# A change to a kernel

A Trainium2 kernel in Tile. Each change is traced through the code before it is run; then its result is given, and at the end why.

## The inputs

From the reference program:

~~~python
kernel_name = 'mk_recurrent_d2_jaxref_r8_9585d6'
~~~

The reference program's inputs, by name, type and shape:

~~~text
L0_attn_x: float32 [4, 512, 128]
L0_attn_Wq: float32 [128, 1024]
L0_attn_Wk: float32 [128, 1024]
L0_attn_Wv: float32 [128, 1024]
L0_attn_Wo: float32 [1024, 128]
L0_attn_betas: float32 [1, 16, 1, 64]
L0_attn_memory0: float32 [1, 16, 64, 64]
L0_attn_z0: float32 [1, 16, 1, 64]
L0_ffn_Wr: float32 [128, 8]
L0_ffn_Wg: float32 [8, 128, 64]
L0_ffn_Wu: float32 [8, 128, 64]
L0_ffn_Wd: float32 [8, 64, 128]
L0_ffn_Sg: float32 [128, 128]
L0_ffn_Su: float32 [128, 128]
L0_ffn_Sd: float32 [128, 128]
L0_ffn_expert_bias: float32 [8]
L1_attn_Wq: float32 [128, 128]
L1_attn_bq: float32 [128]
L1_attn_Wk: float32 [128, 128]
L1_attn_bk: float32 [128]
L1_attn_Wv: float32 [128, 128]
L1_attn_bv: float32 [128]
L1_attn_Wo: float32 [128, 128]
L1_attn_bo: float32 [128]
L1_attn_phase_modulators: float32 [16, 16]
L1_attn_interference_weights: float32 [16]
L1_ffn_wg1: float32 [128, 32]
L1_ffn_bg1: float32 [32]
L1_ffn_wg2: float32 [32, 8]
L1_ffn_w_in: float32 [8, 128, 256]
L1_ffn_w_out: float32 [8, 256, 128]
~~~

## The kernel

This version passes the check below. Parts that the changes do not touch are left out, as marked.

~~~python
import math
from contextlib import ExitStack
from types import SimpleNamespace
import numpy as np
import concourse.bass as bass
import concourse.tile as tile
from concourse import bass_isa, mybir
from concourse.masks import make_identity
from concourse._compat import with_exitstack
F32 = mybir.dt.float32
I32 = mybir.dt.int32
BF16 = mybir.dt.bfloat16
# ... lines 13 to 17 left out
P = 128
B, S, D = 4, 512, 128
# ... lines 20 to 27 left out
ROOM = 64
H1, D1, WL = 16, 8, 16
WC = 8
# ... lines 31 to 39 left out
HALF = 64
# ... lines 41 to 60 left out
class Kernel:
# ... lines 62 to 66 left out
    def load_first(self, pool, pool_attn, crossed=False):
# ... lines 68 to 100 left out
        be = i["L0_attn_betas"][0, :, 0].rearrange("(hp a p) v -> a p hp v", a=2, p=2)
        self.gate = pool_attn.tile([P, 4, 2, DK], F32, name="gate")
        for p in range(2):
            for a in range(2):
                for x in range(2):
                    rows, cols = (a, slice(x, 4, 2))
                    if crossed:
                        rows, cols = (a + x) % 2, slice(2 * a, 2 * a + 2)
# ... lines 109 to 112 left out
    def load_memory(self, pool):
# ... lines 114 to 119 left out
        for p in range(2):
            half = slice(p * 64, p * 64 + 64)
# ... lines 122 to 128 left out
    def load_memory_any(self, pool):
# ... lines 130 to 133 left out
        for p in range(2):
            half = slice(p * 64, p * 64 + 64)
# ... lines 136 to 140 left out
        for p in range(2):
            half = self.mask[p * 64 : p * 64 + 64, :]
# ... lines 143 to 166 left out
    def load_second(self, pool, aside):
# ... lines 168 to 192 left out
        self.wo_rep = pool.tile([P, 4, D], F32, name="wo_rep")
        nc.gpsimd.memset(self.wo_rep, 0.0)
        wo = i["L1_attn_Wo"].rearrange("(q u d) f -> q d u f", u=4, q=4)
        for q in range(4):
            for o in range(2):
                rows = slice(o * 64 + q * WL, o * 64 + (q + 1) * WL)
# ... lines 199 to 238 left out
    def norm_scale(self, mv, rstd, tiles, root=True):
# ... lines 240 to 252 left out
    def mm1(self, *args, **kw):
        return self.pin(self.nc.tensor.matmul(*args, **kw))
    def act1(self, *args, **kw):
        return self.pin(self.nc.scalar.activation(*args, **kw))
    def vec1(self, ins):
        return self.pin(ins)
    def pool1(self, ins):
        return self.pin(ins)
    def wide(self, name):
        bufs = 4 if self.four else 3
# ... lines 263 to 267 left out
    def dma1(self, out, in_):
        return self.pin(self.nc.sync.dma_start(out=out, in_=in_))
# ... lines 270 to 273 left out
        for at in range(0, 96, 32):
# ... lines 275 to 289 left out
    def norm_ffn0(self, layer, aside=None):
# ... lines 291 to 295 left out
        ) as psum:
# ... lines 297 to 315 left out
            def sums(b):
                self.norm_sums(pool, mv, layer, range(b * 4, b * 4 + 4))
# ... lines 318 to 362 left out
                at = pool.tile([P, 4, 2, NE], F32, name=name("at", b), tag="at", bufs=2)
# ... lines 364 to 452 left out
    def attn0(self, xnT, g0, stack, between):
# ... lines 454 to 533 left out
        def last(n):
# ... lines 535 to 600 left out
        def attend(n):
# ... lines 602 to 614 left out
            sums = both[:, 0]
# ... lines 616 to 630 left out
        def output(h):
# ... lines 632 to 639 left out
            two = slice(h * 2, h * 2 + 2)
# ... lines 641 to 711 left out
    def begin_ffn1(self, pool, psum, layer, rooms=False):
# ... lines 713 to 718 left out
        xnT, acc, xn, hid, out = {}, {}, {}, {}, {}
        parts, picked, place, ids, rows, sent, got, marks = ({} for _ in range(8))
# ... lines 721 to 727 left out
            before = pool.tile([P, P], BF16, name="before")
# ... lines 729 to 753 left out
        def sums(b):
            self.norm_sums(pool, mv, layer, range(b * 4, b * 4 + 4))
        def roots(first, end):
            self.norm_root(mv, rstd, slice(first * 4, end * 4))
        def scale(first, end, root=True):
# ... lines 759 to 769 left out
        def split(b):
            rest = parts[b]
# ... lines 772 to 808 left out
            at = pool.tile([P, 4, 2, NE], F32, name=name("at", b), tag="at", bufs=2)
# ... lines 810 to 874 left out
        def send(b, k):
            if k == 0:
# ... lines 877 to 879 left out
                rows[b] = self.rooms.tile([NE * 4 * ROOM, D], F32, name=name("rows", b))
# ... lines 881 to 913 left out
        def fetch(b, at, n=1):
# ... lines 915 to 937 left out
    def ffn1(self, first, between, begun=False):
# ... lines 939 to 944 left out
        for at, (b, e) in enumerate(steps):
# ... lines 946 to 956 left out
    def gate1(self, pool, acc, name):
        t = pool.tile([P, 4, D], F32, name=f"th{name}", tag="pr1", bufs=2)
        self.act1(t, acc, AF.Tanh, scale=0.5)
        self.pool1(self.nc.gpsimd.tensor_scalar(t, t, 0.5, 0.5, ALU.mult, ALU.add))
        self.pool1(self.nc.gpsimd.tensor_mul(acc, acc, t))
# ... lines 962 to 977 left out
    def heads1(self, pool, keep):
        nc = self.nc
        of = {}
# ... lines 981 to 1001 left out
        for k, (a, c) in enumerate((
# ... lines 1003 to 1009 left out
    def mixing1(self, pool, keep, psum):
# ... lines 1011 to 1015 left out
        of = self.heads1(pool, keep)
        self.to_den = keep.tile([P, 2, 4, 4, WL], F32, name="to_den")
        self.to_mix = keep.tile([P, 2, 2, 4, 32], F32, name="to_mix")
        nc.gpsimd.memset(self.to_mix, 0.0)
# ... lines 1020 to 1033 left out
        rows = pool.tile([n, WL, H1], F32, name="rows")
        tmp = pool.tile([n, WL, H1], F32, name="rows_t")
        self.vec1(v.tensor_scalar(rows, self.pm[:n], row, 1.0 / math.pi, ALU.mult, ALU.mult))
        yield
        cols = pool.tile([P, 2, n], F32, name="cols")
        tmpc = pool.tile([P, 2, n], F32, name="cols_t")
        self.vec1(v.tensor_tensor(cols, bc(self.pm_hw, 2, n), bc(col, 1, 2), ALU.mult))
        yield
        self.vec1(v.tensor_scalar_mul(cols, cols, 1.0 / math.pi))
        yield
        for turns, t in ((rows, tmp), (cols, tmpc)):
# ... lines 1045 to 1048 left out
        for out, t in ((rows, tmp), (cols, tmpc)):
# ... lines 1050 to 1062 left out
        ps = psum.tile([P, 2, WL * H1], F32, name="ownp", tag="t")
        for x in range(2):
            self.mm1(
                ps[:, x], lhsT=own[:, x].rearrange("k q r -> k (q r)"),
                rhs=rows.rearrange("k w h -> k (w h)"), start=True, stop=True,
            )
        for x in range(2):
            self.vec1(v.tensor_tensor(
                self.to_den[:, x].rearrange("p u q w -> p w u q"),
# ... lines 1072 to 1076 left out
        self.vec1(v.tensor_tensor(prod, bc(cw, 2, 2), bc(cols, 1, 6), ALU.mult))
# ... lines 1078 to 1086 left out
        for x in range(2):
            for j in range(3):
                nc.gpsimd.tensor_copy(
                    self.to_mix[:, x, :, :, 9 * j : 9 * j + D1], bc(ch[:, 3 * x + j], 3, D1)
                )
        self.act1(self.gate, self.gate, AF.Tanh, scale=0.5)
    def begin1(self):
        nc, keep = self.nc, self.keep1
        self.bounds = keep.tile([P, 2 * B * H1 + 2], F32, name="bounds")
# ... lines 1096 to 1107 left out
        self.first1, self.second1 = (
            [keep.tile([P, 4, S], F32, name=f"{w}{mm}") for mm in range(2)]
            for w in ("first", "second")
        )
        self.third1 = keep.tile([P, 4, S], F32, name="third")
        self.now1, self.banks1, self.inv1, self.prod1 = {}, {}, {}, {}
    def prepare1(self, b, xnT, psum, tag):
        nc, pool, toks = self.nc, self.a1q, xnT[b]
        strip, own, lin, ones = self.sets1[b % 2]
        norms = self.bounds[:, 0 : 2 * B * H1].rearrange("p (a b h) -> p a b h", a=2, b=B)
# ... lines 1118 to 1120 left out
        def spare(what):
            return pool.tile([P, S], F32, name=f"{what}{b}", tag="left", bufs=2)
# ... lines 1123 to 1128 left out
        def tokens(w):
            def pe():
                ps = psum.tile([P, 4, D], F32, name=f"pt{w}{b}", tag=tag[0], bufs=tag[1])
                for k in range(4):
                    self.mm1(
                        ps[:, k, :], lhsT=toks[:, k, :], rhs=self.wt[w],
                        start=True, stop=True,
                    )
                return ps
# ... lines 1138 to 1142 left out
            def rest(ps):
                if w == "v":
                    biased(own[:, :, :, 0:D1], ps)
                    return
                if w == "q":
                    t = spare("tokq").rearrange("p (n d) -> p n d", d=D1)
                    biased(t.rearrange("p (h k) d -> p k h d", k=4), ps)
                    self.pool1(nc.gpsimd.tensor_mul(t, t, t))
                    now["squares" + w] = t
                    return
                twice = pool.tile([P, 4 * H1, 2 * D1], F32, name=f"tok{w}{b}", tag="tok")
                t = twice[:, :, 0:D1]
                biased(t.rearrange("p (h k) d -> p k h d", k=4), ps)
                eng, pin = (nc.gpsimd, self.pool1) if b < 2 else (nc.vector, self.vec1)
                pin(eng.tensor_copy(twice[:, :, D1 : 2 * D1], t))
                def quads(at):
                    pin(eng.tensor_tensor(
                        feat[:, :, at : at + 4], bc(t, 2, 4), moved(twice, SECOND[at], 2, 4),
                        ALU.mult,
                    ))
                now["squares" + w], now["twice_k"] = feat[:, :, 0], twice
                now["quads"] = quads
                quads(0)
                if b < 2:
                    quads(4)
            return pe, rest
        def quads():
            return (lambda: None), (lambda _: now["quads"](4))
        def sizes(w):
            def rest(_):
                size = pool.tile([P, H1, 4], F32, name=f"size{w}{b}", tag="size")
                self.vec1(nc.vector.tensor_reduce(
                    size.rearrange("p h k -> p (h k)"), now["squares" + w], AX.X, ALU.add
                ))
                self.vec1(nc.vector.tensor_reduce(
                    norms[:, int(w == "k"), b], size, AX.X, ALU.max
                ))
            return (lambda: None), rest
        def project(w):
            def pe():
                ps = psum.tile([P, S], F32, name=f"pj{w}{b}", tag=tag[0], bufs=tag[1])
                self.mm1(ps, lhsT=self.wt[w], rhs=toks, start=True, stop=True)
                return ps
            def evict(ps):
                t = pool.tile([P, S], F32, name=f"{w}T{b}", tag=f"{w}T")
                self.act1(t, ps, AF.Identity, bias=self.b1[w])
                return t
            def rest(t):
                if w == "q":
                    now["once"] = self.a1d.tile(
                        [4, D1, 4, S], F32, name=f"qe{b}", tag="qe"
                    )
                    now["table"] = self.a1d.tile(
                        [4, TABLE, 2, 4, S], F32, name=f"qf{b}", tag="qf"
                    )
                    now["rows"] = t
                    if b == 0:
                        for m in range(4):
                            table(m)[1](None)
                dram = now["parts" + w] = self.a1d.tile(
                    [P, 2, 4, S], BF16, name=f"{w}d{b}", tag=f"{w}d"
                )
                left = spare("left" + w)
                for k in range(3):
                    part = pool.tile([P, S], BF16, name=f"part{w}{b}_{k}", tag=f"part{k}")
                    self.pool1(nc.gpsimd.tensor_copy(part, t))
                    if k < 2:
                        self.pool1(nc.gpsimd.tensor_sub(left, t, part))
                        t = left
                    for x, at, end, step in STAND[w][k]:
                        n = len(range(at, end, step))
                        self.dma1(dram[:, x, at:end:step], bc(part, 1, n))
            return pe, rest, evict
        def table(m):
            def rest(_):
                src = now["rows"][m * 32 : m * 32 + 32]
                dst = [now["once"][m]]
                for a in range(2):
                    for at in (1 - a, 1 - a + D1):
                        dst.append(now["table"][m, at : at + D1, a])
                for d in dst:
                    self.dma1(d.rearrange("d r s -> r d s"), src)
            return (lambda: None), rest
        def cubes(m):
            def rest(_):
                n = 16
                quads = feat[:, m * n : (m + 1) * n]
                first, second = (
                    self.feat3[:, :, x * HALF : (x + 1) * HALF].rearrange(
                        "p n (j d) -> p n j d", d=D1
                    ) for x in range(2)
                )
                twice = now["twice_k"][:, m * n : (m + 1) * n]
                v = nc.vector
                self.vec1(v.tensor_tensor(
                    first, bc(twice[:, :, 0:D1], 2, 8), quads, ALU.mult
                ))
                at = THIRD[0]
                self.vec1(v.tensor_copy(second[:, :, 0], twice[:, :, at : at + D1]))
                for j in range(1, 8, 2):
                    at = THIRD[j]
                    if j == 1:
                        self.vec1(v.tensor_tensor(
                            second[:, :, j], twice[:, :, at : at + D1], quads[:, :, j], ALU.mult
                        ))
                        continue
                    self.vec1(v.tensor_tensor(
                        second[:, :, j - 1 : j + 1], moved(twice, THIRD[j - 1], -2, 2),
                        quads[:, :, j - 1 : j + 1], ALU.mult,
                    ))
            return (lambda: None), rest
        def forms(m):
            def pe():
                ps = psum.tile([P, 3 * HALF + 1], F32, name=f"pl{b}_{m}", tag=tag[0], bufs=tag[1])
                for part in range(2):
                    for k in range(4):
                        for r in range(4):
                            h = m * 4 + r
                            at, src = (0, self.feat[:, h, k]) if part == 0 else (
                                HALF, self.feat3[:, r * 4 + k]
                            )
                            self.mm1(
                                ps[r * 32 : r * 32 + 32, at : at + src.shape[-1]],
                                lhsT=self.window1(b, k, h, 0), rhs=src,
                                start=(k == 0), stop=(k == 3),
                            )
                return ps
# ... lines 1270 to 1279 left out
        def turned(mm):
            def pe():
                ps = psum.tile([P, 3, P], F32, name=f"pf{b}_{mm}", tag=tag[0], bufs=tag[1])
                for o in range(2):
                    t = now["forms", 2 * mm + o].rearrange("p (x n) -> p x n", x=3)
                    for x in range(3):
                        self.mm1(
                            ps[o * HALF : (o + 1) * HALF, x], lhsT=t[:, x], rhs=self.ident,
                            start=True, stop=True,
                        )
                return ps
            def rest(ps):
                ps = ps.rearrange("p x (r c) -> p x r c", r=4)[..., 0 : D1 + 1]
                to, count = lin[:, :, mm], self.count
                for x, slot, factor in (
                    (0, 1, SCALE1**2), (1, 0, count[:, 0:1]), (2, 0, count[:, 1:2]),
                    (2, 2, count[:, 2:3]),
                ):
                    self.vec1(nc.vector.tensor_scalar(
                        to[:, x, :, 9 * slot : 9 * slot + 9], ps[:, x], factor, None, ALU.mult
                    ))
            return pe, rest
# ... lines 1302 to 1318 left out
    def operands1(self, b, m):
        nc, now = self.nc, self.now1[b]
        for w in ("k", "q"):
            src = now["parts" + w].rearrange("(m u h d) x i s -> m u (h d x i) s", m=4, u=2, h=2)[m]
            t = self.a1q.tile([P, 2, S], BF16, name=f"{w}_{b}_{m}", tag=f"{w}s", bufs=3)
            self.dma1(t, src.rearrange("u p s -> p u s"))
            now[w, m] = t
    def window1(self, b, k, h, slot):
        at = VALUES + (k * H1 + h) * STRIP - 9 * slot
        return self.now1[b]["strip"][:, at : at + 32]
    def loaded1(self, b, mm, what):
        now = self.now1[b]
        if what == "first":
            src = now["once"].rearrange("m d r s -> (m d) (r s)")[mm * 16 : mm * 16 + 16]
            self.dma1(self.first1[mm].rearrange("p r s -> p (r s)"), bc(src, 1, 8))
            return
        src, row, full = now["table"], 4 * S, 8 * S
        head = TABLE * full
        for o in range(2):
            half = slice(o * HALF, (o + 1) * HALF)
            def load(dst, at, inner):
                self.dma1(dst.rearrange("p r s -> p (r s)"), bass.AP(
# ... lines 1341 to 1344 left out
            if what == "second":
                load(self.second1[mm][half], SECOND[0], [2 * full, 4])
# ... lines 1347 to 1351 left out
    def quads1(self, b, mm, half):
        two = slice(2 * half, 2 * half + 2)
        t = self.second1[mm][:, two]
        self.vec1(self.nc.vector.tensor_mul(t, t, self.first1[mm][:, two]))
    def cubes1(self, b, mm, x, half):
        v, two = self.nc.vector, slice(2 * half, 2 * half + 2)
        quads, first, third = (
            t[:, two] for t in (self.second1[mm], self.first1[mm], self.third1)
# ... lines 1360 to 1366 left out
    def bank1(self, b, mm):
        now, psum = self.now1[b], self.a1p
        def pe():
            out = [
                psum.tile([P, S], F32, name=f"b1_{b}_{mm}_{o}", tag="mix", bufs=2)
                for o in range(2)
            ]
            for x, src in enumerate((self.second1[mm], self.first1[mm], self.third1)):
                for r in range(4):
                    for o in range(2):
                        rows = slice(o * HALF, (o + 1) * HALF)
                        self.mm1(
                            out[o][r * 32 : r * 32 + 32], lhsT=now["lin"][rows, x, mm, r],
                            rhs=src[rows, r], start=(x == 0), stop=(x == 2),
                        )
            return out
        def evict(out):
            for o, ps in enumerate(out):
                t = self.a1.tile([P, S], F32, name=f"bank1_{b}_{mm}_{o}", tag="bank1", bufs=2)
                self.act1(t, ps, AF.Copy)
                self.banks1[b, 2 * mm + o, 1] = t
        return pe, (lambda _: None), evict
    def sums1(self, b, mm):
        psum = self.a1p
        def pe():
            ps = psum.tile([P, S], F32, name=f"den{b}_{mm}", tag="mix", bufs=2)
            for x in range(2):
                for o in range(2):
                    m = 2 * mm + o
                    self.mm1(
                        ps[o * 64 : o * 64 + 64],
                        lhsT=self.to_den[:, x, m].rearrange("p q w -> p (q w)"),
                        rhs=self.banks1[b, m, x], start=(x == 0), stop=(x == 1),
                    )
            return ps
        def rest(ps):
# ... lines 1403 to 1408 stand in the diff
    def quotients1(self, b, mm, x):
        psum = self.a1p
        def pe():
            out = []
            for o in range(2):
                ps = psum.tile([P, S], F32, name=f"mix{b}_{mm}_{x}_{o}", tag="mix", bufs=2)
                rows = slice(o * 64, o * 64 + 64)
                self.mm1(
                    ps, lhsT=self.to_mix[rows, x, mm].rearrange("p q r -> p (q r)"),
                    rhs=self.inv1[b, mm][rows], start=True, stop=True,
                )
                out.append(ps)
            return out
        def rest(out):
            for o in range(2):
                m = 2 * mm + o
                t = self.a1.tile([P, S], F32, name=f"pr{b}_{m}_{x}", tag=f"pr{x}", bufs=4 - 2 * x)
                self.vec1(self.nc.vector.tensor_mul(t, self.banks1[b, m, x], out[o]))
                if x == 0:
                    self.prod1[b, m] = t
                else:
                    self.pool1(
                        self.nc.gpsimd.tensor_add(self.prod1[b, m], self.prod1[b, m], t)
                    )
        return pe, rest
    def output1(self, b, g1):
        nc, psum = self.nc, self.a1p
        def pe():
            po = psum.tile([P, 4, D], F32, name=f"po1_{b}", tag="mix", bufs=2)
            for k in range(4):
                for m in range(4):
                    self.mm1(
                        po[:, k, :], lhsT=self.prod1[b, m][:, k * P : (k + 1) * P],
                        rhs=self.wo_rep[:, m], start=(m == 0), stop=(m == 3),
                    )
            return po
        def rest(po):
            y = self.a1.tile([P, 4, D], F32, name=f"y{b}", tag="pr1", bufs=2)
            self.vec1(nc.vector.tensor_tensor(y, po, bc(self.b1["o"], 1, 4), ALU.add))
            self.pool1(nc.gpsimd.tensor_mul(y, y, g1[b]))
            self.pool1(nc.gpsimd.tensor_add(y, y, self.x[:, b * 4 : b * 4 + 4, :]))
            for k in range(4):
                self.dma1(self.tiles_of(self.out, b * 4 + k), y[:, k])
        return pe, rest
    def large1(self, flag):
        nc, pool, bounds, nb = self.nc, self.a1, self.bounds, 2 * B * H1
        v = nc.vector
        every = pool.tile([P, nb + 2], F32, name="every", bufs=1)
        def first():
# ... lines 1458 to 1461 left out
            self.pool1(nc.gpsimd.partition_all_reduce(every, bounds, P, bass_isa.ReduceOp.max))
        def second():
            big = pool.tile([P, B * H1], F32, name="big", bufs=1)
            self.vec1(v.tensor_mul(big, every[:, 0 : B * H1], every[:, B * H1 : nb]))
            most = pool.tile([P, 1], F32, name="most")
            self.vec1(v.tensor_reduce(most, big, AX.X, ALU.max))
            large = pool.tile([P, 1], F32, name="large")
            self.vec1(v.tensor_reduce(large, every[:, 0 : B * H1], AX.X, ALU.max))
            bad = pool.tile([P, 4], F32, name="bad")
            for k, (value, limit) in enumerate((
                (most, (LIMIT / SCALE1) ** 2), (every[:, nb : nb + 1], SUM_MAX),
                (every[:, nb + 1 : nb + 2], 1.0 / SUM_MIN), (large, BIG),
            )):
                self.vec1(v.tensor_scalar(bad[:, k : k + 1], value, limit, None, ALU.is_gt))
            self.vec1(v.tensor_reduce(most, bad, AX.X, ALU.max))
            self.vec1(v.tensor_copy(flag, most))
        return first, second
    def end1(self, b, g1):
        nc, pool, psum = self.nc, self.a1, self.a1p
        v = nc.vector
        y = pool.tile([P, 4, D], F32, name="ye", tag="pr1", bufs=2)
# ... lines 1483 to 1548 stand in the diff
        out = [
            psum.tile([P, 2, S], F32, name=f"s{i}_{pair}", tag=tag, bufs=bufs)
            for pair in range(2)
        ]
        for r in range(4):
            rows = slice(r % 2 * HALF, r % 2 * HALF + HALF)
            self.mm1(
                out[r // 2][:, r % 2], lhsT=now["k", m][rows, r // 2, k * P : (k + 1) * P],
                rhs=now["q", m][rows, r // 2], start=True, stop=True,
            )
        return out
    def function1(self, i, f, src, place=None):
        out = []
        for pair in range(2):
            if place is not None:
                t = place[:, 2 * pair : 2 * pair + 2]
            else:
                t = self.a1.tile([P, 2, S], F32, name=f"e{f}_{i}_{pair}", tag=f"e{f}", bufs=4)
            if f == 0:
                self.act1(t, src[pair], AF.Exp, scale=SCALE1 * A)
            elif i and pair and i % 16 in RELIEVED[i // 16 == B - 1]:
# ... lines 1570 to 1574 left out
    def opening1(self, psum, tag, bufs):
        e0 = self.function1(0, 0, self.scores1(0, psum, tag, bufs), self.third1)
        self.e1 = [e0, self.function1(0, 1, e0, self.first1[1])]
# ... lines 1578 to 1580 left out
    def attn1(self, xnT, g1, rest):
        nc, tc = self.nc, self.tc
        flag = self.late.tile([P, 1], I32, name="flag")
        with tc.tile_pool(name="a1", bufs=2) as self.a1, tc.tile_pool(
            name="a1p", bufs=1, space=PSUM
        ) as self.a1p:
            pool, psum = self.a1, self.a1p
# ... lines 1588 to 1591 left out
            def over_keys(i, f, ex):
                b, m, k = i // 16, i // 4 % 4, i % 4
                if k == 0 and f == 0:
                    accs[b, m] = psum.tile([P, S], F32, name=f"acc{b}_{m}", tag="acc", bufs=2)
                for r in range(4):
                    self.mm1(
                        accs[b, m][r * 32 : r * 32 + 32],
                        lhsT=self.window1(b, k, m * 4 + r, f + 1),
                        rhs=ex[r // 2][:, r % 2],
                        start=(k == 0 and f == 0), stop=(k == 3 and f == 1),
                    )
            def bank0(b, m):
                t = pool.tile([P, S], F32, name=f"bank0_{b}_{m}", tag="bank0", bufs=3)
                self.vec1(nc.vector.tensor_scalar(
                    t, accs.pop((b, m)), self.now1[b]["ones"][:, m : m + 1], None, ALU.add
                ))
                self.banks1[b, m, 0] = t
# ... lines 1609 to 1621 stand in the diff
            n = B * 16
            first, second, ahead = self.e1
            loads, quads, cubes = {}, {}, {}
            def put(table, at, *what):
                table.setdefault(at, []).append(what)
            for fb in range(B):
                at = fb * 16
                for mm, load, two, other, three, four in (
                    (0, -5, (-1, 0), 1, (0, 2), (4, 6)) if fb else (0, 0, (1, 2), 1, (3, 4), (6, 7)),
                    (1, 1 if fb else 2, (7, 9), 9, (9, 10), (11, 12 if fb == B - 1 else 13)),
                ):
                    for what in ("first", "second"):
                        put(loads, at + load, fb, mm, what)
                    put(loads, at + other, fb, mm, "third")
                    for half in range(2):
                        put(quads, at + two[half], fb, mm, half)
                        put(cubes, at + three[half], fb, mm, 0, half)
                        put(cubes, at + four[half], fb, mm, 1, half)
            waiting, late = [], []
            large = self.large1(flag)
            for i in range(n):
                b, t = i // 16, i % 16
                for f, *args in rest.get(i, []):
                    f(*args)
                if t == 12:
                    self.gate1(pool, g1[b], b)
                if t % 4 == 2:
                    m = t // 4 + (3 if i == 2 else 2)
                    if i != 6 and b + m // 4 < B:
                        self.operands1(b + m // 4, m % 4)
                for which in loads.get(i, []):
                    self.loaded1(*which)
                nxt = i + 1 < n
                for f, e in enumerate((first, second)):
                    over_keys(i, f, e)
                if nxt:
                    e0 = function(i + 1, 0, ahead) if i else ahead
                if i + 2 < n:
                    ahead = scores(i + 2)
                ready = evicted(waiting)
                chunks = [mixing(b, t)] + [
                    x for fb, at in ((b + 1, t), (b + 2, t - 16)) if fb < B
                    for x in self.prepared1(fb, xnT, psum, ("mix", 2)).get(at, [])
                ]
# ... lines 1666 to 1671 stand in the diff
                if t % 4 == 0 and i:
                    bank0((i - 4) // 16, (i - 4) // 4 % 4)
                if nxt:
                    first, second = e0, function(i + 1, 1, e0)
                for which in quads.get(i, []):
                    self.quads1(*which)
                for which in cubes.get(i, []):
                    self.cubes1(*which)
            evicted(waiting)
            bank0(B - 1, 3)
            self.end1(B - 1, g1)
        return flag
    def attn0_any(self, xnT, g0):
        nc, tc = self.nc, self.tc
        with tc.tile_pool(name="a0c", bufs=2) as pool, tc.tile_pool(
            name="a0cp", bufs=2, space=PSUM
        ) as psum:
# ... lines 1689 to 1695 left out
            for b in range(B):
                mz = self.mz0
                for g in range(2):
# ... lines 1699 to 1706 left out
                    cols = attT.rearrange("v s h (r c) -> v (s h r) c", c=16)
                    for p in range(2):
                        n, half = b * 4 + g * 2 + p, slice(p * 64, p * 64 + 64)
                        po = psum.tile([P, D], F32, name=f"po{n}", tag="proj")
                        for c in range(16):
                            nc.tensor.matmul(
                                po, lhsT=cols[half, :, c], rhs=self.wo[half, c, :],
                                start=(c == 0), stop=(c == 15),
                            )
                        sg = pool.tile([P, D], F32, name=f"sg{n}", tag="sg")
                        nc.vector.tensor_mul(sg, po, g0[b][:, g * 2 + p, :])
                        nc.vector.tensor_add(self.x[:, n, :], self.x[:, n, :], sg)
    def project0_any(self, pool, psum, xnT, b, g):
        nc = self.nc
        outs = []
        for wi, w in enumerate(self.wqkv):
# ... lines 1723 to 1746 left out
    def segment0_any(self, pool, psum, name, s, qT, kT, vT, sqT, attT, mz, vone, last):
        nc = self.nc
        halves = [slice(0, 64), slice(64, 128)]
# ... lines 1750 to 1756 left out
        pr = pool.tile([P, 8, 64], F32, name=f"pr{name}", tag="pr")
        nc.vector.scalar_tensor_tensor(
            pr, sc, 1.0 / math.sqrt(DK), bc(self.mask, 1, 8), ALU.mult, ALU.add
        )
        nmx = pool.tile([P, 8], F32, name=f"nmx{name}", tag="nmx")
        nc.vector.tensor_reduce(nmx, pr, AX.X, ALU.max, negate=True)
        nc.vector.tensor_add(pr, pr, bc(nmx, 2, 64))
        nc.scalar.activation(pr, pr, AF.Exp)
        den = pool.tile([P, 8], F32, name=f"den{name}", tag="den")
        nc.vector.tensor_reduce(den, pr, AX.X, ALU.add)
        nc.vector.reciprocal(den, den)
        nc.vector.tensor_mul(pr, pr, bc(den, 2, 64))
# ... lines 1769 to 1775 left out
        if not last:
# ... lines 1777 to 1789 left out
        for p in range(2):
# ... lines 1791 to 1798 left out
            nc.vector.reciprocal(rm, mm[:, :, DK])
            nc.vector.tensor_mul(t2[:, :, p, :], mm[:, :, 0:DK], bc(rm, 2, DK))
        if not last:
# ... lines 1802 to 1814 left out
        for hp in range(4):
            nc.tensor.transpose(
                pp[:, hp].rearrange("j p i -> j (p i)"),
                pr[:, 2 * hp : 2 * hp + 2, :].rearrange("i a j -> i (a j)"),
# ... lines 1819 to 1841 left out
    def project1_any(self, xnT, keep):
# ... lines 1843 to 1846 left out
        ) as psum:
            for w in ("q", "k"):
                t = keep.tile([P, 4, NT, P], F32, name=f"l1{w}T")
                for u in range(4):
                    for b in range(B):
# ... lines 1852 to 1861 left out
            self.v = keep.tile([P, NT, D], F32, name="l1v")
            for b in range(B):
                ps = psum.tile([P, 4, D], F32, name=f"pv1_{b}", tag="pv", bufs=2)
# ... lines 1865 to 1872 left out
    def attn1_any(self, g1):
        nc, tc = self.nc, self.tc
        tag = "c"
        with tc.tile_pool(name=f"a1{tag}", bufs=2) as pool, tc.tile_pool(
            name=f"a1p{tag}", bufs=2, space=PSUM
        ) as psum:
            for b in range(B):
                for qt in range(4):
                    n = b * 4 + qt
                    comb = pool.tile([P, D], F32, name=f"comb{tag}{n}", tag="comb")
# ... lines 1883 to 1888 left out
                    po = psum.tile([P, D], F32, name=f"po1{tag}{n}", tag="o")
                    nc.tensor.matmul(po, lhsT=cT, rhs=self.w1["o"], start=True, stop=True)
                    y = pool.tile([P, D], F32, name=f"y{tag}{n}", tag="y")
                    nc.vector.tensor_tensor(y, po, self.b1["o"], ALU.add)
                    nc.gpsimd.tensor_mul(y, y, g1[b][:, qt, :])
                    nc.gpsimd.tensor_add(y, y, self.x[:, n, :])
                    nc.sync.dma_start(out=self.tiles_of(self.out, n), in_=y)
    def head1(self, pool, psum, name, n, b, h, comb):
        nc = self.nc
        u, rows = h // 4, slice((h % 4) * 32, (h % 4) * 32 + D1)
        ps = psum.tile([P, S], F32, name=f"s{name}", tag="s")
        nc.tensor.matmul(
            ps, lhsT=self.qk["q"][rows, u, n, :],
            rhs=self.qk["k"][rows, u, b * 4 : b * 4 + 4, :], start=True, stop=True,
        )
        acc = pool.tile([P, S], F32, name=f"acc{name}", tag="acc")
        for w0 in range(0, WL, WC):
            part = f"{name}_{w0}"
            ex = pool.tile([P, WC, S], F32, name=f"ex{part}", tag="ex", bufs=3)
            den = pool.tile([P, WC], F32, name=f"den{part}", tag="den")
            scl = self.scl[:, h, w0 : w0 + WC]
            nc.vector.tensor_tensor(ex, bc(ps, 1, WC), bc(scl, 2, S), ALU.mult)
            tu = pool.tile([P, WC, S], F32, name=f"tu{part}", tag="tu", bufs=1)
            tm = pool.tile([P, WC, S], F32, name=f"tm{part}", tag="tm", bufs=1)
# ... lines 1913 to 1919 left out
            for w in range(WC):
                nc.scalar.activation(
                    ex[:, w, :], ex[:, w, :], AF.Exp, bias=nmx[:, w : w + 1],
                    accum_out=den[:, w : w + 1],
                )
            nc.vector.reciprocal(den, den)
            nc.vector.tensor_mul(den, den, self.iw[:, w0 : w0 + WC])
            for w in range(WC):
                if w0 + w == 0:
                    nc.vector.tensor_scalar_mul(acc, ex[:, w, :], den[:, w : w + 1])
                else:
                    nc.vector.scalar_tensor_tensor(
                        acc, ex[:, w, :], den[:, w : w + 1], acc, ALU.mult, ALU.add
                    )
        pt = psum.tile([P, 4, P], F32, name=f"pt{name}", tag="pt")
        for k in range(4):
            nc.tensor.transpose(pt[:, k, :], acc[:, k * P : (k + 1) * P], self.ident)
# ... lines 1937 to 1946 left out
    def run(self):
# ... lines 1948 to 1960 left out
        self.x = self.top.tile([P, NT, D], F32, name="x")
        late = self.late = ctx.enter_context(tc.tile_pool(name="late", bufs=1))
        with tc.tile_pool(name="wf1", bufs=1) as wf1, tc.tile_pool(name="f1", bufs=1) as f1:
# ... lines 1964 to 1976 left out
            with tc.tile_pool(name="ap0", bufs=1, space=PSUM) as self.banks:
                left = self.attn0(xnT, g0, stack, {
                    18: [(first.sums, 0)], 19: [(first.sums, 1)],
# ... lines 1980 to 1988 left out
            with tc.tile_pool(name="ap", bufs=1, space=PSUM) as psum:
                self.banks = psum
                second, prep = ExitStack(), []
                def begin():
# ... lines 1993 to 1998 left out
                    self.keep1, self.a1q, self.a1d = map(second.enter_context, (keep, a1q, dram))
# ... lines 2000 to 2006 left out
                def prepare():
                    each = prep.pop(0)
                    for pe, rest, *evict in each if isinstance(each, list) else [each]:
                        ps = pe()
                        after = rest(evict[0](ps) if evict else ps)
# ... lines 2012 to 2018 left out
                between = {
                    1: [(f.sums, 2)], 2: [(left[0],)], 3: [(left[1],), (begin,)] + marks(1, 0, 1),
                    4: marks(1, 2, 3) + [(f.sums, 3), (f.scale, 2, 4)] + sends(1, 0, 1),
# ... lines 2022 to 2031 left out
                    18: [(f.up2, B - 1, NE // 2 - 1), (self.opening1, psum, "w", 3)],
# ... lines 2033 to 2040 left out
        rest = {}
        for b, at, then in ((2, 20, 33), (3, 28, 50)):
            for k in range(8):
                rest.setdefault(at + k, []).append((first.fetch, b, k))
            for k in range(3):
                rest.setdefault(then + k, []).append((first.joined, b, k))
        flag = self.attn1(first.xnT, first.acc, rest)
        second.close()
# ... lines 2049 to 2051 left out
    def run_any(self):
        tc = self.tc
        with tc.tile_pool(name="wf1c", bufs=1) as wf1:
# ... lines 2055 to 2062 left out
            ) as psum:
                first = self.begin_ffn1(pool, psum, 3)
                for b in range(B):
                    first.sums(b)
                first.scale(0, B)
                for b in range(B):
# ... lines 2069 to 2071 left out
                for b in range(B):
                    self.gate1(pool, first.acc[b], f"c{b}")
        with tc.tile_pool(name="keep", bufs=1) as keep:
# ... lines 2075 to 2078 left out
            self.attn1_any(first.acc)
# ... lines 2080 to 2083 left out
def kernel(**inputs):
# ... lines 2085 to 2089 left out
    for name in inputs:
        a = _np.ascontiguousarray(inputs[name])
        arrays[f"in_{name}_dram"] = a
        args[name] = nc.dram_tensor(
# ... lines 2094 to 2103 left out
~~~

## The check

Each version is built for the chip and then run in the instruction-level simulator with its race detector on. The run must end, and the outputs must be finite and agree with the reference within bounds. A version can fail by a data race, a semaphore race, a deadlock, NaN or inf, wrong values, a read of memory that it has not written, or a refusal by the build. The simulator fills memory that was never written with NaN and refuses most reads of bytes that still belong to an earlier tile. Tile gives a tile its slot at its first write; tiles of one tag take their slots in the order in which the code first writes them, while other ready work may be reordered; a deadlock over slots is found when the kernel is built.

## Change 1, to the kernel above

~~~diff
--- before.py
+++ after.py
@@ -1403,6 +1403,8 @@
             t = self.inv1[b, mm] = self.a1.tile([P, S], F32, name=f"inv{b}_{mm}", tag="inv", bufs=1)
             def inverse(half):
                 self.vec1(self.nc.vector.reciprocal(t[:, half], ps[:, half]))
+            if b == B - 1:
+                return inverse(slice(0, S))
             inverse(slice(0, S // 2))
             return lambda: inverse(slice(S // 2, S))
         return pe, rest
@@ -1483,66 +1485,117 @@
         x = self.x[:, b * 4 : b * 4 + 4, :]
         self.pool1(nc.gpsimd.tensor_mul(y, g1[b], bc(self.b1["o"], 1, 4)))
         self.pool1(nc.gpsimd.tensor_add(y, y, x))
-        den = psum.tile([P, 4, P], F32, name="dene", tag="acc", bufs=2)
-        inv = pool.tile([P, 4, P], F32, name="inve", tag="inv", bufs=1)
+        den = psum.tile([P, 2, P], F32, name="dene", tag="acc", bufs=2)
+        inv = pool.tile([P, 2, P], F32, name="inve", tag="inv", bufs=1)
         out = [psum.tile([P, 2, S], F32, name=f"oute{k}", tag="s", bufs=2) for k in range(2)]
-        mixed, prods = {}, {}
+        prods = {}
         def cols(k):
             return slice(k * P, (k + 1) * P)
-        def begun(k):
-            for m in range(2):
+        def begun(m):
+            for k in range(4):
                 self.mm1(
                     out[k // 2][:, k % 2, 0:D], lhsT=self.prod1[b, m][:, cols(k)],
                     rhs=self.wo_rep[:, m], start=(m == 0), stop=False,
                 )
-        def sums(half):
-            two = slice(half * 2 * P, (half + 1) * 2 * P)
+        def sums(j):
             for x in range(2):
-                for o in range(2):
+                for half in range(2):
                     self.mm1(
-                        den[o * 64 : o * 64 + 64, 2 * half : 2 * half + 2],
-                        lhsT=self.to_den[:, x, 2 + o].rearrange("p q w -> p (q w)"),
-                        rhs=self.banks1[b, 2 + o, x][:, two], start=(x == 0), stop=(x == 1),
-                    )
-        def inverse(k):
-            self.vec1(v.reciprocal(inv[:, k], den[:, k]))
-        def mix(k):
+                        den[half * 64 : half * 64 + 64, j],
+                        lhsT=self.to_den[:, x, 3].rearrange("p q w -> p (q w)"),
+                        rhs=self.banks1[b, 3, x][:, cols(2 * half + j)],
+                        start=(x == 0), stop=(x == 1),
+                    )
+        def inverse(j):
+            self.vec1(v.reciprocal(inv[:, j], den[:, j]))
+        def mix(j):
             ps = [
-                psum.tile([P, 2, P], F32, name=f"mixe{k}_{o}", tag="mix", bufs=2)
-                for o in range(2)
+                psum.tile([P, 2, P], F32, name=f"mixe{j}_{half}", tag="mix", bufs=2)
+                for half in range(2)
             ]
-            t = prods[k] = pool.tile([P, 2, 2, P], F32, name=f"pre{k}", tag="pr0", bufs=4)
+            t = prods[j] = pool.tile([P, 2, 2, P], F32, name=f"pre{j}", tag="pr0", bufs=4)
             for x in range(2):
-                for o in range(2):
-                    rows = slice(o * 64, o * 64 + 64)
+                for half in range(2):
+                    rows = slice(half * 64, half * 64 + 64)
                     self.mm1(
-                        ps[o][:, x], lhsT=self.to_mix[rows, x, 1].rearrange("p q r -> p (q r)"),
-                        rhs=inv[rows, k], start=True, stop=True,
-                    )
-            for x in range(2):
-                for o in range(2):
+                        ps[half][:, x], lhsT=self.alone1[rows, 1, x], rhs=inv[rows, j],
+                        start=True, stop=True,
+                    )
+            for half in range(2):
+                for x in range(2):
                     self.vec1(v.tensor_mul(
-                        t[:, x, o], self.banks1[b, 2 + o, x][:, cols(k)], ps[o][:, x]
+                        t[:, half, x], self.banks1[b, 3, x][:, cols(2 * half + j)], ps[half][:, x]
                     ))
         def output(k):
-            po, t = out[k // 2][:, k % 2, 0:D], prods[k]
+            po, t = out[k // 2][:, k % 2, 0:D], prods[k % 2][:, k // 2]
             for x in range(2):
-                for o in range(2):
-                    self.mm1(
-                        po, lhsT=t[:, x, o], rhs=self.wo_rep[:, 2 + o], start=False,
-                        stop=(x == 1 and o == 1),
-                    )
+                self.mm1(
+                    po, lhsT=t[:, x], rhs=self.wo_rep[:, 3], start=False, stop=(x == 1),
+                )
             r = pool.tile([P, D], F32, name=f"re{k}", tag="re", bufs=1)
             self.vec1(v.tensor_mul(r, po, g1[b][:, k]))
             self.vec1(v.tensor_add(y[:, k], r, y[:, k]))
             self.dma1(self.tiles_of(self.out, b * 4 + k), y[:, k])
-        for k in range(4):
-            begun(k)
+        alone, rest = self.quotients_alone(b)
         for f, k in (
-            (sums, 0), (inverse, 0), (sums, 1), (inverse, 1), (mix, 0), (inverse, 2), (mix, 1),
-            (output, 0), (inverse, 3), (mix, 2), (output, 1), (mix, 3), (output, 2), (output, 3),
+            (begun, 0), (begun, 1), (sums, 0), (inverse, 0), (sums, 1), (lambda _: rest(alone()), 0),
+            (mix, 0), (inverse, 1), (begun, 2), (mix, 1),
+            (output, 0), (output, 2), (output, 1), (output, 3),
         ):
             f(k)
+    def alone(self, b):
+        self.alone1 = self.first1[0][:, 0].rearrange("p (m x r) -> p m x r", m=2, x=2)
+        for half in range(2):
+            for m in range(2):
+                for x in range(2):
+                    self.dma1(
+                        self.alone1[half * 64 : half * 64 + 64, m, x],
+                        self.to_mix[m * 64 : m * 64 + 64, x, 1].rearrange("p q r -> p (q r)"),
+                    )
+    def sums_alone(self, b):
+        def pe():
+            ps = self.a1p.tile([P, S], F32, name=f"dena{b}", tag="mix", bufs=2)
+            for x in range(2):
+                for half in range(2):
+                    self.mm1(
+                        ps[half * 64 : half * 64 + 64, 0 : S // 2],
+                        lhsT=self.to_den[:, x, 2].rearrange("p q w -> p (q w)"),
+                        rhs=self.banks1[b, 2, x][:, half * S // 2 : (half + 1) * S // 2],
+                        start=(x == 0), stop=(x == 1),
+                    )
+            return ps
+        def rest(ps):
+            t = self.inv1[b, 2] = self.a1.tile([P, S], F32, name=f"inva{b}", tag="bank0", bufs=3)
+            self.vec1(self.nc.vector.reciprocal(t[:, 0 : S // 2], ps[:, 0 : S // 2]))
+        return pe, rest
+    def quotients_alone(self, b):
+        def pe():
+            out = [
+                self.a1p.tile([P, 2, S // 2], F32, name=f"mixa{b}_{half}", tag="mix", bufs=2)
+                for half in range(2)
+            ]
+            for x in range(2):
+                for half in range(2):
+                    rows = slice(half * 64, half * 64 + 64)
+                    self.mm1(
+                        out[half][:, x], lhsT=self.alone1[rows, 0, x],
+                        rhs=self.inv1[b, 2][rows, 0 : S // 2], start=True, stop=True,
+                    )
+            return out
+        def rest(out):
+            ts = [
+                self.a1.tile([P, S], F32, name=f"pra{b}_{x}", tag=f"pr{x}", bufs=4 - 2 * x)
+                for x in range(2)
+            ]
+            for half, ps in enumerate(out):
+                at = slice(half * S // 2, (half + 1) * S // 2)
+                for x in range(2):
+                    self.vec1(self.nc.vector.tensor_mul(
+                        ts[x][:, at], self.banks1[b, 2, x][:, at], ps[:, x]
+                    ))
+                self.pool1(self.nc.gpsimd.tensor_add(ts[0][:, at], ts[0][:, at], ts[1][:, at]))
+            self.prod1[b, 2] = ts[0]
+        return pe, rest
     def scores1(self, i, psum, tag, bufs):
         b, m, k = i // 16, i // 4 % 4, i % 4
         now = self.now1[b]
@@ -1609,13 +1662,15 @@
             def mixing(b, t):
                 if t in (1, 5, 6, 11) and b == 0:
                     return None
-                den, first, second, last = (9, 12, 13, 14) if b == B - 1 else (10, 13, 14, 15)
+                end = b == B - 1
+                first, second, last, out = (11, 12, 13, 10) if end else (13, 14, 15, 11)
                 return {
                     1: lambda: self.sums1(b - 1, 1), 5: lambda: self.quotients1(b - 1, 1, 0),
-                    6: lambda: self.quotients1(b - 1, 1, 1), 11: lambda: self.output1(b - 1, g1),
-                    8: lambda: self.bank1(b, 0), den: lambda: self.sums1(b, 0),
+                    6: lambda: self.quotients1(b - 1, 1, 1), out: lambda: self.output1(b - 1, g1),
+                    8: lambda: self.bank1(b, 0), 9 if end else 10: lambda: self.sums1(b, 0),
                     first: lambda: self.quotients1(b, 0, 0),
                     second: lambda: self.quotients1(b, 0, 1), last: lambda: self.bank1(b, 1),
+                    **({14: lambda: self.sums_alone(b)} if end else {}),
                 }.get(t, lambda: None)()
             def evicted(waiting):
                 return [(rest, evict[0](ps) if evict else ps) for ps, rest, *evict in waiting]
@@ -1666,6 +1721,8 @@
                 waiting = [(pe(), *more) for pe, *more in filter(None, chunks)]
                 for f in late:
                     f()
+                if b == B - 1 and t == 9:
+                    self.alone(b)
                 if b == B - 1 and t in (3, 11):
                     large[t // 8]()
                 late = [f for f in [rest(x) for rest, x in ready] if f]
~~~

### Trace

1. The hunks in order.
 - `sums1`: for `b == B - 1` the reciprocal of `[P, 512]` is done whole, tag `inv` (bufs=1).
 - `end1`: `dene`/`inve` shrink to `[P, 2, P]`. `begun` takes m and loops k. `sums`, `inverse` and `mix` take j and handle bank 3 only. `output` uses `prods[k % 2][:, k // 2]`, and the order list is new.
 - `alone`: 8 DMAs from `to_mix` into `first1[0][:, 0]`.
 - `sums_alone`: PSUM `mix`, SBUF `inva3` in tag `bank0`.
 - `quotients_alone`: two `mix` tiles, `pra3_0` in `pr0`, `pra3_1` in `pr1`.
 - `mixing`: for the last batch, output at 10, quotients at 11 and 12, `bank1` at 13, `sums_alone` at 14.
 - Loop: `self.alone(b)` at b=3, t=9.

2. Dictionary keys in `mixing`. With `end` they are 1, 5, 6, 10, 8, 9, 11, 12, 13, 14, none repeated. Without it they are 1, 5, 6, 11, 8, 10, 13, 14, 15, the old values. For b=0 the early return still covers 1, 5, 6, 11. Earlier batches are unchanged.

3. Is `inv3_0` whole before `quotients1(3,0,0)` reads it? `sums1(3,0)` runs pe at t=9. Its rest runs at t=10 in `late = [f for f in [rest(x) ...`, and now writes columns 0..511. The reading pe is traced at t=11. `inverse` returns None, and the filter `if f` drops it. With the old split, the second half would have run from `late` at t=11 after that pe, so the early return is what makes 11 legal.

4. Are the inputs of `sums1(3,0)` present at t=9? `bank1(3,0)` has pe at 8, and its evict runs at t=9 in `ready = evicted(waiting)`, ahead of the new pe. `bank0(3,0)` is at t=4 and `bank0(3,1)` at t=8. Present.

5. `output1(2)` at t=10 reads `prod1[2,0..3]`. The last add comes from `quotients1(2,1,1)`, pe 6 and rest 7. Its PSUM tile takes one `mix` slot and is read by the rest at t=11. `quotients1(3,0,0)` at t=11 needs two slots: the one of `den3_0` (read at t=10) and the one of `po1_2`. The y operation that frees the latter needs a `pr1` slot, whose earlier holders `pr2_2_1` and `pr2_3_1` ended at t=7. Nothing it needs depends on the waiting matmul, so no cycle forms.

6. Does `bank1(3,1)` at t=13 read finished features? For the last batch `four` is (11, 12), so the last `cubes1(3,1,1,1)` is traced at the end of t=12. The pe at 13 follows. Its evict at t=14 takes both `bank1` slots; their holders `banks1[3,0,1]` and `[3,1,1]` are last read by the rest of `quotients1(3,0,1)` at t=13. This closes with a margin of one step.

7. `sums_alone(3)` at t=14 reads `banks1[3,2,0]`, written by `bank0` at t=12, and `banks1[3,2,1]`, written by the evict at t=14 before the pe. Columns: half 0 reads 0:256, half 1 reads 256:512; outputs go to partitions 0..63 and 64..127, columns 0:256. The Trainium skill's PSUM page puts `first_mm` clearing at bank × quadrant. The halves cover quadrants 0-1 and 2-3, so the interleaved starts do not clear each other. The rest at t=15 writes only `t[:, 0:256]`, and `quotients_alone` reads `[rows, 0 : S // 2]`. No unwritten column is read.

8. `bank0` tag, bufs=3. First writes run 3_0 (t=4), 3_1 (t=8), 3_2 (t=12), `inva3` (t=15), 3_3 (after the loop). 3_0 and 3_1 are last read by the rest of `quotients1(3,0,0)` at t=12. `inva3` takes one freed slot and 3_3 the other. Live are 3_2, `inva3`, 3_3: three tiles in three slots.

9. `alone` overwrites `first1[0][:, 0]`. Does anything read the old data afterwards? The `first` and `second` loads for fb=3, mm=0 land at 48-5=43, quads at 47 and 48, cubes at 48, 50, 52, 54, and `bank1(3,0)` at 56. The DMAs are traced at 57, and no load of mm=0 follows. `opening1` uses `third1` and `first1[1]`, only at the start. Row `[:, 0]` has 512 columns, split into m=2, x=2, r=128; each source `to_mix[.., x, 1]` is 4·32=128 wide and 64 partitions tall. The eight DMAs cover both halves and all (m, x), so every byte is written. `to_mix` itself is set in `mixing1` before attention.

10. Meaning of the copy: `alone1[rows, 0, x]` holds `to_mix[0:64, x, 1]`, which the old code used for bank 2 (o=0). Index 1 holds rows 64:128, for bank 3. Each copy sits on the same partitions as its rhs, `inva3` or `inve`, so both matmul operands start at 0 or at 64. K is 64 on both sides.

11. Different row tiles into one bank? The skill's PSUM page warns of that collision. In `quotients_alone` and in `mix`, half 0 writes only `out[0]`/`ps[0]` and half 1 only index 1; these are two live tiles in separate banks. `[P, 2, 256]` F32 is 2048 bytes, exactly one bank. The two starts on x=0 and x=1 are complete single matmuls, so cleared bits lose nothing.

12. `end1` accumulation. Each k owns one bank: `out[k // 2][:, k % 2]` is 2 KiB apart. `begun(0)` starts it, `begun(1)` and `begun(2)` add, `output(k)` adds x=0 and x=1 of bank 3 and stops at x=1. `begun(2)` comes before every output. All four head groups enter exactly once.

13. `sums(1)` uses start in the bank of `sums(0)`. The earlier group is already complete, and only bits are cleared, not data. `inverse(0)` reads between them, serialised per bank by the tile dependencies. `mix(0)` needs only `inv[:, 0]`; `inverse(1)` precedes `mix(1)`.

14. Indices: `mix(j)` stores `t[:, half, x]` from `cols(2 * half + j)`. For `output(2)`, `prods[0][:, 1]` gives half 1, j 0, column block 2. For `output(1)`, `prods[1][:, 0]` gives block 1. Both agree.

15. `pr0`, bufs=4: tiles in order are `prod1[3,0]`, `prod1[3,1]`, `pra3_0`, `pre0`, `pre1`. The fifth needs one of the earlier ones released; `begun(0)` and `begun(1)` read the first two at the front of the list. `pr1`, bufs=2: `pr3_0_1` and `pr3_1_1` end with the adds at t=13; then `ye` holds one slot and `pra3_1` the other, with no later tile. Had another `pr1` tile followed these two, the release of one would matter; none does.

16. `mix` at the end: `b1_3_1` pair evicted at 14, `dena3` read at 15, `mixa` pair read in `rest(alone())`, then `mixe0` and `mixe1` pairs. Each pair's readers are traced before the next pair. `inve` waits for `inv3_0`, last read at t=12. `dene` fits an `acc` slot after `bank0(3,2)` at t=12.

17. Engine rules: each `tensor_mul` has one PSUM input, GpSimd's `tensor_add` touches only SBUF, and DMA goes SBUF to SBUF. `prod1[3,2]` is set in `rest` before `begun(2)` looks it up.

18. No fault stands. The riskiest new access is the overwrite of `first1[0]` by `alone`; it is closed by `8: lambda: self.bank1(b, 0)` as its last reader, one step before `t == 9`. The `bank0` slot shared with `inva3` is next, closed by the reads at t=12. The forecast is a clean run with the same values up to rounding order.

Verdict before the run: it passes the check (chance of passing: 88 in 100).

### Result

The version passed the check.

## Why change 1 passed

A near version deadlocked:

~~~text
DeadlockException: Deadlock detected!
Tile inve_9987 (needed by I-10002, InstReciprocal from kernel.py::1510) is waiting for a slot of tag 'inv' of pool 'a1' (bufs=1); all of that tag's slots are held by inva3_9979.
If the tiles on a line above must be live at the same time, raise bufs= for their tag or give some of them another tag.
  line 2157, in kernel: with tile.TileContext(nc) as tc:
~~~

From that version to this one:

~~~diff
--- before.py
+++ after.py
@@ -1566,5 +1566,5 @@
             return ps
         def rest(ps):
-            t = self.inv1[b, 2] = self.a1.tile([P, S], F32, name=f"inva{b}", tag="inv", bufs=1)
+            t = self.inv1[b, 2] = self.a1.tile([P, S], F32, name=f"inva{b}", tag="bank0", bufs=3)
             self.vec1(self.nc.vector.reciprocal(t[:, 0 : S // 2], ps[:, 0 : S // 2]))
         return pe, rest
~~~

The easiest place to break is the slot of `inva3`, which must stay live across the first reciprocal of `end1`. The order there is `(sums, 0), (inverse, 0), (sums, 1), (lambda _: rest(alone()), 0)`: `inverse(0)` first writes `inve` before the matmuls of `quotients_alone` have read `self.inv1[b, 2]`.

In the near version both tiles used tag `inv` with `bufs=1`. The message says that `inve_9987`, needed by the reciprocal I-10002, waits while `inva3_9979` holds the only slot. Its release needs the matmuls of `alone()`. They come behind `sums(1)`, which writes the bank of `den` that `inverse(0)` reads. A likely closing edge is that bank dependency together with the order on the tensor engine; the message names the two tiles, their tag and the waiting reciprocal but no such edge, and the body of `pin` is left out.

The line `tag="bank0", bufs=3` removes the wait. Tag `inv` then runs from `inv3_0`, last read by the matmuls at t=12, straight to `inve`. In `bank0`, the tiles of banks 3_0 and 3_1 are last read in the rest traced at t=12. Bank 3_2, `inva3` and bank 3_3 therefore fit three slots.

The rule comes from the message and the stated slot order: a tile cannot take a slot while all of its tag's slots are held and each holder's last reader must come after that tile's first write.

The trace in hindsight. The forecast was right. Step 8 decided it, by counting bank 3_2, `inva3` and bank 3_3 in three slots of `bank0`; step 16 completed it with "`inve` waits for `inv3_0`, last read at t=12". Recounted, both hold. The trace did not say that `inve` is written before `inva3` is read, which is why the separate tag matters. The pass settles, for the build and the simulator, the doubts on slots in steps 5, 15 and 16 and on the overwrite in step 9; behaviour on a chip was not run.

To carry over. When a new tile is written under an existing tag, list the tag's tiles in first-write order and, where a tile finds all of that tag's slots held, check that some holder's last reader does not have to wait for that tile's first write. Here a tile carried from the loop into `end1` needed a slot apart from `inve`.
